# Quantised product with residual, LayerNorm and a top-2 expert feed-forward

A Trainium2 kernel in raw Bass, and a series of changes to it. Each change is traced through the code, then its result is given.

Five engine programs share hand-placed SBUF buffers and eight PSUM banks, and named semaphores alone order them. The sync engine loads `x`, context chunks and weights; the scalar engine quantises to 8-bit codes, and GpSimd centres the codes into bf16. The tensor engine transposes the codes, forms row and column sums, and multiplies the codes together with high and low parts of the zero-point terms; the vector engine scales the product into `xres`. LayerNorm and a three-way router then choose two experts per batch, and loops over the four batch-expert pairs run both feed-forward layers with operands split into high and low parts. `scratch`, the `w_slot[1]` region and the `act_hi`/`act_lo` region are reused by several phases, so waits must separate each phase's readers from the next writers.

## The inputs

The reference program's inputs, by name, type and shape:

~~~text
x: float32 [2, 512, 1024]
ctx_4096: float32 [2, 1024, 1024]
L0_xattn_x1_scale: float32 [1]
L0_xattn_x1_zp: float32 [1]
L0_xattn_x2_scale: float32 [1]
L0_xattn_x2_zp: float32 [1]
L0_ffn_gate_w: float32 [1025, 3]
L0_ffn_gate_b: float32 [3]
L0_ffn_w1: float32 [3, 1024, 1024]
L0_ffn_b1: float32 [3, 1024]
L0_ffn_w2: float32 [3, 1024, 1024]
L0_ffn_b2: float32 [3, 1024]
~~~

## The kernel

This version passes the check below.

~~~python
from contextlib import ExitStack
import concourse.bass as bass
from concourse import mybir
B, S, D = 2, 512, 1024
KC = 1024
P = 128
NE = 3
TOP_K = 2
VISION = int(S * 0.3)
LN_EPS = 1e-5
QC = 128.0
TT = S // P
KT = D // P
H = D // 2
PAIRS = B * TOP_K
UNITS = 4
CH = 4
RAW = 8
CTXN = B * KT
ALU = mybir.AluOpType
ACT = mybir.ActivationFunctionType
AX = mybir.AxisListType
F32 = mybir.dt.float32
F32R = mybir.dt.float32r
BF16 = mybir.dt.bfloat16
U8 = mybir.dt.uint8
I32 = mybir.dt.int32
ATT_BANK = [[0, 2, 6, 0], [2, 0, 4, 6]]
COL_BANK = [4, 6]
ROW_BANK = [6, 2]
Q1T_BANK = [6, 7, 6, 7, 4, 5, 4, 5]
B1T_BANK = 3
HT_BANK = [[4, 0], [4, 6]]
LOGIT_BANK = [6, 0]
RATIO_BANK = [7, 1]
TURN_BANK = 4
EXPERT_ACT = [ACT.Tanh, ACT.Gelu, ACT.Silu]
def build(nc, x, ctx_in, s1, z1, s2, z2, gate_w, gate_b, w1, b1, w2, b2, out):
    x_v = x.rearrange("b (t p) d -> (b t) p d", p=P)
    out_v = out.rearrange("b (t p) d -> (b t) p d", p=P)
    ctx_v = ctx_in.rearrange("b (k p) n -> (b k) p n", p=P)
    w1_v = w1.rearrange("e (k p) n -> p (e k) n", p=P)
    w2_v = w2.rearrange("e (k p) n -> p (e k) n", p=P)
    b1_v = b1.rearrange("e (f p) -> (e f) p", p=P)
    with ExitStack() as st:
        at = [(nc.sbuf_base + 63) // 64 * 64]
        def sb(name, shape, dt, offset=None):
            size = {F32: 4, F32R: 4, I32: 4, BF16: 2, U8: 1}[dt]
            for n in shape[1:]:
                size *= n
            here = at[0] if offset is None else offset
            if offset is None:
                at[0] += (size + 31) // 32 * 32
            return nc.alloc_sbuf_tensor_at(name, shape, dt, offset=here)
        def sem(name):
            return st.enter_context(nc.semaphore(name))
        w_hi, w_lo = [], []
        w_slot = []
        for i in range(2):
            w_slot.append(at[0])
            w_hi.append(sb(f"w_hi{i}", [P, KT, H], F32R))
            w_lo.append(sb(f"w_lo{i}", [P, KT, H], F32R))
        raw = sb("raw", [P, RAW, D], F32)
        xres = sb("xres", [P, B * TT, D], F32)
        hT_hi = sb("hT_hi", [P, KT, S], F32R)
        hT_lo = sb("hT_lo", [P, KT, S], F32R)
        act_at = at[0]
        act_hi = sb("act_hi", [P, KT, S], F32R)
        act_lo = sb("act_lo", [P, KT, S], F32R)
        hbuf = sb("hbuf", [P, 2, D], F32)
        b2row = hbuf[:, 0, :]
        scratch = sb("scratch", [P, 2, H], F32)
        lgT = scratch[0:8, 0, :]
        ctxq = [sb(f"ctxq{b}", [P, KT, D], BF16, act_at + b * KT * D * 2) for b in range(B)]
        o = w_slot[1]
        q1T = []
        for b in range(B):
            q1T.append(sb(f"q1T{b}", [P, KT, S], BF16, o)); o += KT * S * 2
        q1 = sb("q1", [P, 2, D], BF16, o); o += 2 * D * 2
        q1u = sb("q1u", [P, 2, D], U8, o); o += 2 * D
        ctxu = sb("ctxu", [P, 2, D], U8, o); o += 2 * D
        term_cols = sb("term_cols", [P, D], F32R, o); o += D * 4
        term_rows = sb("term_rows", [P, S], F32R, o); o += S * 4
        ident = sb("ident", [P, P], F32)
        ident_b = sb("ident_b", [P, P], BF16)
        ones = sb("ones", [P, P], F32)
        ones_b = sb("ones_b", [P, P], BF16)
        vis_text = sb("vis_text", [P, 2, TT], F32)
        gw = sb("gw", [P, KT, 4], F32)
        gw_parts = sb("gw_parts", [P, KT, 8], F32R)
        gw_last = sb("gw_last", [P, NE], F32)
        gb = sb("gb", [P, NE], F32)
        b1n = sb("b1n", [NE * KT, P], F32)
        b1T = sb("b1T", [P, NE * KT], F32)
        qp = sb("qp", [P, 4], F32)
        qc = sb("qc", [P, 8], F32)
        inv1, inv2, s12, d1, d2, cd, kd = (qc[:, i:i + 1] for i in range(7))
        q1_scale = sb("q1_scale", [P, B * TT], F32)
        q1_bias = sb("q1_bias", [P, B * TT], F32)
        bn = sb("bn", [P, TT, 2, 6], F32)
        mv = sb("mv", [P, TT, 2], F32)
        var = sb("var", [P, TT], F32)
        std = sb("std", [P, TT], F32)
        rt = sb("rt", [P, 3, TT], F32)
        rstd = sb("rstd", [P, TT], F32)
        absum = sb("absum", [P, B * TT], F32)
        vt = sb("vt", [P, 2, TT], F32)
        vts = sb("vts", [P, 2], F32)
        ratio = sb("ratio", [P, 3], F32)
        gbias = sb("gbias", [P, NE], F32)
        lg = sb("lg", [P, NE, TT], F32)
        ex = sb("ex", [P, NE, TT], F32)
        sc = sb("sc", [P, NE, TT], F32)
        sel = sb("sel", [P, 8, TT], F32)
        pick = sb("pick", [1, 8], F32)
        expert = sb("expert", [1, PAIRS], I32)
        gate = sb("gate", [P, PAIRS * TT], F32)
        ps = st.enter_context(nc.psum_tensor("ps", [P, 8, 512], F32))
        x_in = [sem(f"x_in{i}") for i in range(B * TT)]
        raw_in = [sem(f"raw_in{i}") for i in range(RAW)]
        small_in = sem("small_in")
        b2_in = sem("b2_in")
        raw_done = sem("raw_done")
        const_ready = sem("const_ready")
        qc_ready = sem("qc_ready")
        gw_ready = sem("gw_ready")
        rowsum_ps = sem("rowsum_ps")
        logitT_ps = sem("logitT_ps")
        logitT_ready = sem("logitT_ready")
        scales_in = sem("scales_in")
        dve_step = sem("dve_step")
        var_ready = sem("var_ready")
        std_ready = sem("std_ready")
        q1u_ready = sem("q1u_ready")
        q1_ready = sem("q1_ready")
        q1T_ps = sem("q1T_ps")
        q1T_ready = sem("q1T_ready")
        ctxq_ready = sem("ctxq_ready")
        attn_done = sem("attn_done")
        colsum_ps = sem("colsum_ps")
        row_full = sem("row_full")
        col_full = sem("col_full")
        row_term_ready = sem("row_term_ready")
        col_term_ready = sem("col_term_ready")
        q1_scale_ready = sem("q1_scale_ready")
        term_const = sem("term_const")
        term_hi = sem("term_hi")
        x1_ready = sem("x1_ready")
        h_ready = sem("h_ready")
        hT_ps = sem("hT_ps")
        hT_hi_ready = sem("hT_hi_ready")
        hT_lo_ready = sem("hT_lo_ready")
        abs_ready = sem("abs_ready")
        vt_ready = sem("vt_ready")
        ratio_ps = sem("ratio_ps")
        logit_ps = sem("logit_ps")
        exp_in = sem("exp_in")
        exp_ready = sem("exp_ready")
        sel_ready = sem("sel_ready")
        b1T_ps = sem("b1T_ps")
        b1T_ready = sem("b1T_ready")
        w_hi_ready = sem("w_hi_ready")
        g1_done = sem("g1_done")
        act_ready = sem("act_ready")
        act_lo_ready = sem("act_lo_ready")
        g2_done = sem("g2_done")
        y2_done = sem("y2_done")
        b2_used = sem("b2_used")
        out_done = [sem(f"out_done{b}") for b in range(B)]
        SMALL = 4
        def raw_chunk(n):
            return raw[:, n, :].rearrange("p (k n) -> p k n", k=2)
        block = st.enter_context(nc.Block())
        def store_results(eng, b):
            for m in range(2 * TT):
                eng.wait_ge(y2_done, (TOP_K * b + TOP_K - 1) * 2 * TT + m + 1)
                t, c = b * TT + m % TT, (m // TT) * H
                eng.dma_start(out_v[t, :, c:c + H], xres[:, t, c:c + H]).then_inc(out_done[b], 16)
            eng.wait_ge(out_done[b], 16 * 2 * TT)
        @block.sync
        def _(sp):
            def load_x(b):
                for i in range(b * TT, (b + 1) * TT):
                    sp.dma_start(xres[:, i, :], x_v[i]).then_inc(x_in[i], 16)
            def load_ctx(c):
                if c >= RAW:
                    sp.wait_ge(raw_done, c - RAW + 1)
                sp.dma_start(raw[:, c % RAW, :], ctx_v[c]).then_inc(raw_in[c % RAW], 16)
            load_x(0)
            with nc.allow_non_contiguous_dma(reason="small operands"):
                for i, a in enumerate((s1, z1, s2, z2)):
                    sp.dma_start(qp[:, i:i + 1], a.to_broadcast([P, 1])).then_inc(scales_in, 16)
                for c in range(KT):
                    load_ctx(c)
                load_x(1)
                sp.wait_ge(const_ready, 3)
                sp.dma_start(gw[:, :, 0:NE], gate_w[0:D, :].rearrange("(k p) e -> p k e", p=P)
                             ).then_inc(small_in, 16)
                sp.dma_start(gw_last[:], gate_w[D:D + 1, :].to_broadcast([P, NE])).then_inc(small_in, 16)
                sp.dma_start(gb[:], gate_b.rearrange("(a e) -> a e", a=1).to_broadcast([P, NE])
                             ).then_inc(small_in, 16)
                sp.dma_start(b1n[:], b1_v).then_inc(small_in, 16)
            for c in range(KT, CTXN):
                load_ctx(c)
            with sp.Fori(0, PAIRS) as p:
                sp.wait_ge(sel_ready, p + 1)
                e = sp.value_load(expert[0:1, bass.ds(p, 1)], min_val=0, max_val=NE - 1)
                for j in range(UNITS):
                    w_v = w1_v if j < 2 else w2_v
                    for g in range(CH):
                        n = CH * j + g
                        sp.wait_ge(raw_done, p * (UNITS * CH) + (CTXN + n - RAW + 1))
                        sp.dma_start(raw_chunk(n % RAW),
                                     w_v[:, bass.ds(e * KT + 2 * g, 2), (j % 2) * H:(j % 2 + 1) * H],
                                     ).then_inc(raw_in[n % RAW], 16)
                        if n == RAW:
                          sp.dma_start(b2row, b2[bass.ds(e, 1), :].to_broadcast([P, D])).then_inc(b2_in, 16)
            store_results(sp, 1)
        @block.gpsimd
        def _(pool):
            nc.gpsimd.memset(ones[:], 1.0).then_inc(const_ready, 1)
            nc.gpsimd.memset(ones_b[:], 1.0).then_inc(const_ready, 1)
            nc.gpsimd.memset(gw[:], 0.0).then_inc(const_ready, 1)
            pool.wait_ge(const_ready, 3)
            nc.gpsimd.affine_select(out=ident[:], in_=ones[:], compare_op=ALU.is_equal, fill=0.0, base=0,
                                    pattern=[[-1, P]], channel_multiplier=1).then_inc(const_ready, 1)
            nc.gpsimd.affine_select(out=ident_b[:], in_=ones_b[:], compare_op=ALU.is_equal, fill=0.0, base=0,
                                    pattern=[[-1, P]], channel_multiplier=1).then_inc(const_ready, 1)
            nc.gpsimd.affine_select(out=vis_text[:, 0, :], in_=ones[:, 0:TT], compare_op=ALU.is_ge, fill=0.0,
                                    base=VISION - 1, pattern=[[-P, TT]], channel_multiplier=-1
                                    ).then_inc(const_ready, 1)
            nc.gpsimd.affine_select(out=vis_text[:, 1, :], in_=ones[:, 0:TT], compare_op=ALU.is_ge, fill=0.0,
                                    base=-VISION, pattern=[[P, TT]], channel_multiplier=1
                                    ).then_inc(const_ready, 1)
            nc.gpsimd.memset(term_cols[:].bitcast(F32), 0.0).then_inc(term_const, 1)
            nc.gpsimd.memset(term_rows[:].bitcast(F32), 0.0).then_inc(term_const, 1)
            pool.wait_ge(term_const, 2)
            for i in (0, 32):
                nc.gpsimd.memset(term_rows[i:i + 1, :].bitcast(F32), 1.0).then_inc(term_const, 1)
                nc.gpsimd.memset(term_cols[64 + i:65 + i, :].bitcast(F32), 1.0).then_inc(term_const, 1)
            pool.wait_ge(term_const, 6)
            def centre_ctx(c):
                pool.wait_ge(raw_done, c + 1)
                nc.gpsimd.tensor_scalar(ctxq[c // KT][:, c % KT, :], ctxu[:, c % 2, :], -QC, 1.0,
                                        ALU.add, ALU.mult).then_inc(ctxq_ready, 1)
            def centre_q1(i):
                pool.wait_ge(q1u_ready, i + 1)
                if i >= 2:
                    pool.wait_ge(q1T_ps, i - 1)
                nc.gpsimd.tensor_scalar(q1[:, i % 2, :], q1u[:, i % 2, :], -QC, 1.0,
                                        ALU.add, ALU.mult).then_inc(q1_ready, 1)
            centre_q1(0)
            centre_q1(1)
            centre_ctx(0)
            centre_ctx(1)
            centre_q1(2)
            centre_q1(3)
            for k in range(2, KT + 4):
                centre_ctx(k)
            for t in range(TT):
                centre_q1(TT + t)
                centre_ctx(KT + TT + t)
            pool.wait_ge(ctxq_ready, B * KT)
            pool.wait_ge(attn_done, TT)
            full = scratch[:].rearrange("p a n -> p (a n)")
            pool.wait_ge(row_full, 2)
            nc.gpsimd.tensor_copy(term_rows[64:97, :], scratch[64:97, 0, :]).then_inc(term_hi, 1)
            pool.wait_ge(term_hi, 1)
            nc.gpsimd.tensor_tensor(term_rows[96:97, :], scratch[96:97, 0, :], term_rows[96:97, :].bitcast(F32),
                                    ALU.subtract).then_inc(row_term_ready, 1)
            pool.wait_ge(row_term_ready, 2)
            pool.wait_ge(col_full, 4)
            nc.gpsimd.tensor_copy(term_cols[0:33, :], full[0:33]).then_inc(term_hi, 1)
            pool.wait_ge(term_hi, 2)
            nc.gpsimd.tensor_tensor(term_cols[32:33, :], full[32:33], term_cols[32:33, :].bitcast(F32),
                                    ALU.subtract).then_inc(col_term_ready, 1)
            store_results(pool, 0)
        @block.scalar
        def _(act):
            def sqrt_var(i, a, z):
                act.wait_ge(var_ready, i)
                nc.scalar.activation(std[:, a:z], var[:, a:z], ACT.Sqrt).then_inc(std_ready, 1)
            def quant_ctx(c):
                act.wait_ge(raw_in[c % RAW], 16 * (c // RAW + 1))
                if c >= 2:
                    act.wait_ge(ctxq_ready, c - 1)
                nc.scalar.activation(ctxu[:, c % 2, :], raw[:, c % RAW, :], ACT.Identity,
                                     bias=qp[:, 3:4], scale=inv2).then_inc(raw_done, 1)
            def quant_x(i):
                act.wait_ge(q1_scale_ready, min(i // 2, 2) + 1)
                if i >= 2:
                    act.wait_ge(q1_ready, i - 1)
                nc.scalar.activation(q1u[:, i % 2, :], xres[:, i, :], ACT.Identity,
                                     bias=q1_bias[:, i:i + 1], scale=q1_scale[:, i:i + 1]).then_inc(q1u_ready, 1)
            def full_row_term(b):
                act.wait_ge(rowsum_ps, b + 1)
                if b:
                    act.wait_ge(row_term_ready, b)
                nc.scalar.activation(scratch[64:97, 0, :], ps[64:97, ROW_BANK[b], :], ACT.Identity,
                                     bias=cd[64:97], scale=d2[64:97]).then_inc(row_full, 1)
            def full_col_term(b):
                act.wait_ge(colsum_ps, b + 1)
                if b:
                    act.wait_ge(col_term_ready, b)
                for c in range(2):
                    nc.scalar.activation(scratch[0:33, c, :], ps[0:33, COL_BANK[b] + c, :], ACT.Copy,
                                         scale=d1[0:33]).then_inc(col_full, 1)
            def split_h(b, t):
                i = b * TT + t
                act.wait_ge(h_ready, i + 1)
                if i:
                    act.wait_ge(abs_ready, i)
                junk = scratch[:].rearrange("p a n -> p (a n)") if b else raw[:, 0, :]
                nc.scalar.activation(junk, hbuf[:, t % 2, :], ACT.Abs,
                                     accum_out=absum[:, i:i + 1]).then_inc(abs_ready, 1)
                act.wait_ge(hT_ps, i + 1)
                for c in range(2):
                    nc.scalar.activation(hT_hi[:, 4 * c:4 * c + 4, t * P:(t + 1) * P],
                                         ps[:, HT_BANK[b][t % 2] + c, :].rearrange("p (k s) -> p k s", k=4),
                                         ACT.Copy).then_inc(hT_hi_ready, 1)
            def gate_logits(b):
                act.wait_ge(logitT_ps, b + 1)
                if b == 0:
                    act.wait_ge(col_term_ready, B)
                nc.scalar.activation(lgT, ps[0:8, LOGIT_BANK[b], :], ACT.Copy).then_inc(logitT_ready, 1)
            def gate_exp(b):
                act.wait_ge(exp_in, b + 1)
                nc.scalar.activation(ex[:], lg[:], ACT.Exp).then_inc(exp_ready, 1)
            nc.scalar.preload_act_table(ACT.Sqrt)
            def load_q1T(t):
                act.wait_ge(q1T_ps, TT + t + 1)
                nc.scalar.activation(q1T[1][:, :, t * P:(t + 1) * P],
                                     ps[:, Q1T_BANK[TT + t], :].bitcast(BF16).rearrange("p (k s) -> p k s", k=KT),
                                     ACT.Copy).then_inc(q1T_ready, 1)
            sqrt_var(1, 0, 2)
            quant_x(0)
            quant_x(1)
            quant_ctx(0)
            sqrt_var(2, 2, 4)
            quant_ctx(1)
            quant_x(2)
            quant_x(3)
            for k in range(2, KT):
                quant_ctx(k)
            full_row_term(0)
            full_col_term(0)
            quant_ctx(KT)
            quant_ctx(KT + 1)
            sqrt_var(3, 0, TT)
            quant_ctx(KT + 2)
            quant_ctx(KT + 3)
            quant_x(4)
            quant_ctx(KT + 4)
            quant_x(5)
            quant_ctx(KT + 5)
            load_q1T(0)
            quant_x(6)
            quant_ctx(KT + 6)
            load_q1T(1)
            quant_x(7)
            quant_ctx(KT + 7)
            load_q1T(2)
            load_q1T(3)
            sqrt_var(4, 0, 3)
            full_row_term(1)
            full_col_term(1)
            split_h(0, 0)
            sqrt_var(5, 3, 4)
            for t in range(1, TT):
                split_h(0, t)
            nc.scalar.preload_act_table(ACT.Exp)
            gate_logits(0)
            gate_exp(0)
            def w_hi_chunk(n_of_p, p, n):
                u, g = n // CH, n % CH
                act.wait_ge(raw_in[n % RAW], p * (16 * UNITS * CH // RAW) + 16 * (CTXN // RAW + n // RAW + 1))
                if g == 0 and n_of_p is not None:
                    act.wait_ge(*n_of_p)
                nc.scalar.activation(w_hi[u % 2][:, 2 * g:2 * g + 2, :], raw_chunk(n % RAW), ACT.Copy
                                     ).then_inc(w_hi_ready, 1)
            for g in range(CH):
                w_hi_chunk(None, 0, g)
            with act.Fori(0, B) as b:
                for s in range(TOP_K):
                    p = b * TOP_K + s
                    e = act.value_load(expert[0:1, bass.ds(p, 1)], min_val=0, max_val=NE - 1)
                    for ee in range(NE):
                        with act.If(e == ee):
                            nc.scalar.preload_act_table(EXPERT_ACT[ee])
                            for f in range(KT):
                                j, g = f // TT, f % TT
                                act.wait_ge(g1_done, p * KT + f + 1)
                                if f >= 2:
                                    act.wait_ge(act_lo_ready, p * KT + f - 1)
                                bias = b1T[:, ee * KT + f:ee * KT + f + 1]
                                nc.scalar.activation(scratch[:, f % 2, :], ps[:, f % 2, :], EXPERT_ACT[ee],
                                                     bias=bias)
                                nc.scalar.activation(act_hi[:, f, :], ps[:, f % 2, :], EXPERT_ACT[ee],
                                                     bias=bias).then_inc(act_ready, 1)
                                w_hi_chunk((g1_done, p * KT + (TT if j else 1)), p, CH * (j + 1) + g)
                    for g in range(CH):
                        w_hi_chunk((g1_done, p * KT + 2 * TT), p, CH * 3 + g)
                    if s == 0:
                        for g in range(CH):
                            w_hi_chunk((g2_done, p * KT + TT), p, CH * 4 + g)
                    else:
                        with act.If(b == 0):
                            sqrt_var(6, 0, TT)
                            for t in range(TT):
                                split_h(1, t)
                            gate_logits(1)
                            gate_exp(1)
                            for g in range(CH):
                                w_hi_chunk((g2_done, 2 * KT - TT), 1, CH * 4 + g)
        @block.vector
        def _(dve):
            steps = [0]
            def then(ins):
                steps[0] += 1
                ins.then_inc(dve_step, 1)
                dve.wait_ge(dve_step, steps[0])
            V = nc.vector
            def tile_stats(b, t, src):
                for c in range(2):
                    last = V.bn_stats(bn[:, t, c, :], src[:, c * H:(c + 1) * H])
                then(last)
                then(V.bn_aggr(mv[:, t, :], bn[:, t].rearrange("p a s -> p (a s)")))
            def var_out(a, z):
                V.tensor_scalar(var[:, a:z], mv[:, a:z, 1], LN_EPS, None, ALU.add).then_inc(var_ready, 1)
            def rsqrt(i, a, z):
                r0, r1, r2 = (rt[:, j, a:z] for j in range(3))
                dve.wait_ge(std_ready, i)
                then(V.reciprocal(r0, std[:, a:z]))
                then(V.tensor_tensor(r1, r0, var[:, a:z], ALU.mult))
                then(V.tensor_tensor(r2, r1, r0, ALU.mult))
                then(V.tensor_scalar(r1, r2, -0.5, 1.5, ALU.mult, ALU.add))
                then(V.tensor_tensor(rstd[:, a:z], r1, r0, ALU.mult))
            def q1_scales(b, a, z):
                scale, bias = q1_scale[:, b * TT + a:b * TT + z], q1_bias[:, b * TT + a:b * TT + z]
                then(V.tensor_scalar(scale, rstd[:, a:z], inv1, None, ALU.mult))
                then(V.tensor_tensor(bias, scale, mv[:, a:z, 0], ALU.mult))
                V.tensor_scalar(bias, bias, -1.0, qp[:, 1:2], ALU.mult, ALU.add).then_inc(q1_scale_ready, 1)
            def x_stats(b, t):
                dve.wait_ge(x_in[b * TT + t], 16)
                tile_stats(b, t, xres[:, b * TT + t, :])
            def load_q1T(t):
                dve.wait_ge(q1T_ps, t + 1)
                V.tensor_copy(q1T[0][:, :, t * P:(t + 1) * P],
                              ps[:, Q1T_BANK[t], :].bitcast(BF16).rearrange("p (k s) -> p k s", k=KT)
                              ).then_inc(q1T_ready, 1)
            def split_terms():
                full = scratch[:].rearrange("p a n -> p (a n)")
                dve.wait_ge(term_const, 6)
                dve.wait_ge(row_full, 1)
                then(V.tensor_copy(term_rows[64:97, :], scratch[64:97, 0, :]))
                V.tensor_tensor(term_rows[96:97, :], scratch[96:97, 0, :], term_rows[96:97, :].bitcast(F32),
                                ALU.subtract).then_inc(row_term_ready, 1)
                dve.wait_ge(col_full, 2)
                then(V.tensor_copy(term_cols[0:33, :], full[0:33]))
                V.tensor_tensor(term_cols[32:33, :], full[32:33], term_cols[32:33, :].bitcast(F32),
                                ALU.subtract).then_inc(col_term_ready, 1)
            def attn_add(b, t):
                i = b * TT + t
                dve.wait_ge(attn_done, i + 1)
                for c in range(2):
                    xt = xres[:, i, c * H:(c + 1) * H]
                    last = V.scalar_tensor_tensor(out=xt, in0=ps[:, ATT_BANK[b][t] + c, :], scalar=s12, in1=xt,
                                                  op0=ALU.mult, op1=ALU.add)
                last.then_inc(x1_ready, 1)
            def x1_stats(b, t):
                i = b * TT + t
                dve.wait_ge(x1_ready, i + 1)
                tile_stats(b, t, xres[:, i, :])
            def h_tile(b, t):
                i = b * TT + t
                if b and t == 0:
                    dve.wait_ge(b2_used, TOP_K * TT)
                if t >= 2:
                    dve.wait_ge(hT_ps, i - 1)
                    dve.wait_ge(abs_ready, i - 1)
                V.tensor_scalar(hbuf[:, t % 2, :], xres[:, i, :], mv[:, t, 0:1], rstd[:, t:t + 1],
                                ALU.subtract, ALU.mult).then_inc(h_ready, 1)
            def h_lo(b, t):
                i = b * TT + t
                for c in range(2):
                    dve.wait_ge(hT_hi_ready, 2 * i + c + 1)
                    V.tensor_tensor(hT_lo[:, 4 * c:4 * c + 4, t * P:(t + 1) * P],
                                    ps[:, HT_BANK[b][t % 2] + c, :].rearrange("p (k s) -> p k s", k=4),
                                    hT_hi[:, 4 * c:4 * c + 4, t * P:(t + 1) * P].bitcast(F32),
                                    ALU.subtract).then_inc(hT_lo_ready, 1)
            def router_bias(b):
                dve.wait_ge(abs_ready, (b + 1) * TT)
                ab = absum[:, b * TT:(b + 1) * TT]
                V.tensor_tensor(vt[:, 0, :], vis_text[:, 0, :], ab, ALU.mult).then_inc(vt_ready, 1)
                V.tensor_tensor(vt[:, 1, :], vis_text[:, 1, :], ab, ALU.mult).then_inc(vt_ready, 1)
                dve.wait_ge(ratio_ps, b + 1)
                then(V.tensor_reduce(vts[:], ps[:, RATIO_BANK[b], 0:2 * TT].rearrange("p (a t) -> p a t", a=2),
                                     AX.X, ALU.add))
                then(V.tensor_scalar(ratio[:, 0:1], vts[:, 0:1], 1.0 / (VISION * D), 1e-8, ALU.mult, ALU.add))
                then(V.reciprocal(ratio[:, 1:2], ratio[:, 0:1]))
                then(V.tensor_scalar(ratio[:, 2:3], vts[:, 1:2], 1.0 / ((S - VISION) * D), ratio[:, 1:2],
                                     ALU.mult, ALU.mult))
                then(V.scalar_tensor_tensor(out=gbias[:], in0=gw_last[:], scalar=ratio[:, 2:3], in1=gb[:],
                                            op0=ALU.mult, op1=ALU.add))
            def choose(b):
                dve.wait_ge(logit_ps, b + 1)
                lps = ps[:, TURN_BANK, 0:8 * TT].rearrange("p (t e) -> p e t", e=8)
                for e in range(NE):
                    last = V.tensor_scalar(sc[:, e, :], lps[:, e, :], gbias[:, e:e + 1], None, ALU.add)
                then(last)
                for e in range(NE):
                    last = V.tensor_tensor(sc[:, e, :], lps[:, 4 + e, :], sc[:, e, :], ALU.add)
                then(last)
                top, low, mid, a, c = (sel[:, i, :] for i in range(5))
                then(V.tensor_tensor(a, sc[:, 0, :], sc[:, 1, :], ALU.max))
                then(V.tensor_tensor(top, a, sc[:, 2, :], ALU.max))
                for e in range(NE):
                    last = V.tensor_tensor(lg[:, e, :], sc[:, e, :], top, ALU.subtract)
                last.then_inc(exp_in, 1)
                dve.wait_ge(exp_ready, b + 1)
                V.tensor_tensor(a, ex[:, 0, :], ex[:, 1, :], ALU.max)
                then(V.tensor_tensor(c, ex[:, 0, :], ex[:, 1, :], ALU.min))
                V.tensor_tensor(low, c, ex[:, 2, :], ALU.min)
                then(V.tensor_tensor(top, a, ex[:, 2, :], ALU.max))
                one = lambda i: pick[0:1, i:i + 1]
                e0 = lambda e: ex[0:1, e, 0:1]
                V.tensor_tensor(one(0), e0(0), top[0:1, 0:1], ALU.is_lt)
                V.tensor_tensor(one(1), e0(1), top[0:1, 0:1], ALU.is_lt)
                V.tensor_tensor(one(2), e0(1), low[0:1, 0:1], ALU.is_le)
                then(V.tensor_tensor(one(3), e0(2), low[0:1, 0:1], ALU.is_le))
                V.scalar_tensor_tensor(out=expert[0:1, 2 * b:2 * b + 1], in0=one(1), scalar=1.0, in1=one(0),
                                       op0=ALU.add, op1=ALU.mult).then_inc(sel_ready, 1)
                V.scalar_tensor_tensor(out=one(4), in0=one(1), scalar=1.0, in1=one(0),
                                       op0=ALU.add, op1=ALU.mult)
                then(V.scalar_tensor_tensor(out=one(5), in0=one(3), scalar=2.0, in1=one(2),
                                            op0=ALU.mult, op1=ALU.max))
                then(V.tensor_tensor(one(6), one(4), one(5), ALU.add))
                V.tensor_scalar(expert[0:1, 2 * b + 1:2 * b + 2], one(6), -1.0, 3.0, ALU.mult, ALU.add
                                ).then_inc(sel_ready, 1)
            def gate_values(b):
                top, _, mid, a, c, d, e, f = (sel[:, i, :] for i in range(8))
                V.tensor_tensor(mid, a, ex[:, 2, :], ALU.min)
                then(V.tensor_tensor(d, ex[:, 0, :], ex[:, 1, :], ALU.add))
                then(V.tensor_tensor(e, d, ex[:, 2, :], ALU.add))
                V.tensor_tensor(mid, mid, c, ALU.max)
                then(V.reciprocal(f, e))
                V.tensor_tensor(top, top, f, ALU.mult)
                then(V.tensor_tensor(mid, mid, f, ALU.mult))
                then(V.tensor_tensor(a, top, mid, ALU.add))
                then(V.tensor_scalar(c, a, 1e-8, None, ALU.add))
                then(V.reciprocal(a, c))
                V.tensor_tensor(gate[:, 8 * b:8 * b + 4], top, a, ALU.mult)
                then(V.tensor_tensor(gate[:, 8 * b + 4:8 * b + 8], mid, a, ALU.mult))
            def w_lo_chunk(p, n):
                u, g = n // CH, n % CH
                dve.wait_ge(w_hi_ready, p * (UNITS * CH) + n + 1)
                V.tensor_tensor(w_lo[u % 2][:, 2 * g:2 * g + 2, :], raw_chunk(n % RAW),
                                w_hi[u % 2][:, 2 * g:2 * g + 2, :].bitcast(F32), ALU.subtract
                                ).then_inc(raw_done, 1)
            def dve_constants():
                dve.wait_ge(scales_in, 16 * 4)
                V.reciprocal(inv1, qp[:, 0:1])
                V.reciprocal(inv2, qp[:, 2:3])
                V.tensor_tensor(s12, qp[:, 0:1], qp[:, 2:3], ALU.mult)
                V.tensor_scalar(d1, qp[:, 1:2], -1.0, QC, ALU.mult, ALU.add)
                then(V.tensor_scalar(d2, qp[:, 3:4], -1.0, QC, ALU.mult, ALU.add))
                then(V.tensor_scalar(kd, d1, float(KC), None, ALU.mult))
                V.tensor_tensor(cd, kd, d2, ALU.mult).then_inc(qc_ready, 1)
            def gate_weights():
                dve.wait_ge(small_in, 16 * SMALL)
                then(V.tensor_copy(gw_parts[:, :, 0:4], gw[:]))
                V.tensor_tensor(gw_parts[:, :, 4:8], gw[:], gw_parts[:, :, 0:4].bitcast(F32), ALU.subtract
                                ).then_inc(gw_ready, 1)
            x_stats(0, 0)
            x_stats(0, 1)
            var_out(0, 2)
            dve_constants()
            rsqrt(1, 0, 2)
            q1_scales(0, 0, 2)
            x_stats(0, 2)
            x_stats(0, 3)
            var_out(2, 4)
            rsqrt(2, 2, 4)
            q1_scales(0, 2, 4)
            for t in range(TT):
                load_q1T(t)
            for t in range(3):
                x_stats(1, t)
            split_terms()
            x_stats(1, 3)
            var_out(0, TT)
            gate_weights()
            rsqrt(3, 0, TT)
            q1_scales(1, 0, TT)
            for t in range(3):
                attn_add(0, t)
                x1_stats(0, t)
            var_out(0, 3)
            rsqrt(4, 0, 3)
            h_tile(0, 0)
            h_tile(0, 1)
            attn_add(0, 3)
            x1_stats(0, 3)
            var_out(3, 4)
            dve.wait_ge(b1T_ps, 1)
            V.tensor_copy(b1T[:], ps[:, B1T_BANK, 0:NE * KT]).then_inc(b1T_ready, 1)
            h_lo(0, 0)
            rsqrt(5, 3, 4)
            h_tile(0, 2)
            h_lo(0, 1)
            h_tile(0, 3)
            h_lo(0, 2)
            router_bias(0)
            h_lo(0, 3)
            choose(0)
            attn_add(1, 0)
            gate_values(0)
            attn_add(1, 1)
            x1_stats(1, 0)
            for g in range(CH):
                w_lo_chunk(0, g)
            x1_stats(1, 1)
            attn_add(1, 2)
            x1_stats(1, 2)
            attn_add(1, 3)
            x1_stats(1, 3)
            var_out(0, TT)
            with dve.Fori(0, B) as b:
                for s in range(TOP_K):
                    p = b * TOP_K + s
                    for f in range(KT):
                        dve.wait_ge(act_ready, p * KT + f + 1)
                        V.tensor_tensor(act_lo[:, f, :], scratch[:, f % 2, :], act_hi[:, f, :].bitcast(F32),
                                        ALU.subtract).then_inc(act_lo_ready, 1)
                        w_lo_chunk(p, CH * (f // TT + 1) + f % TT)
                        if f >= TT:
                            t = f - TT
                            if t == 0:
                                dve.wait_ge(b2_in, p * 16 + 16)
                                dve.wait_ge(act_lo_ready, p * KT + f)
                            xt = xres[:, bass.ds(b * TT + t, 1), :].rearrange("p a n -> p (a n)")
                            V.scalar_tensor_tensor(out=xt, in0=b2row, scalar=gate[:, bass.ds(p * TT + t, 1)],
                                                   in1=xt, op0=ALU.mult, op1=ALU.add).then_inc(b2_used, 1)
                    def result(m):
                        if m == 0:
                            dve.wait_ge(b2_used, p * TT + TT)
                        dve.wait_ge(g2_done, p * KT + m + 1)
                        c = (m // TT) * H
                        xt = xres[:, bass.ds(b * TT + m % TT, 1), c:c + H].rearrange("p a n -> p (a n)")
                        V.scalar_tensor_tensor(out=xt, in0=ps[:, 2 + m % 2, :],
                                               scalar=gate[:, bass.ds(p * TT + m % TT, 1)],
                                               in1=xt, op0=ALU.mult, op1=ALU.add).then_inc(y2_done, 1)
                    if s == 0:
                        for m in range(TT):
                            w_lo_chunk(p, CH * 3 + m)
                            result(m)
                        for g in range(CH):
                            w_lo_chunk(p, CH * 4 + g)
                            result(TT + g)
                    else:
                        with dve.If(b == 0):
                            rsqrt(6, 0, TT)
                            h_tile(1, 0)
                            h_tile(1, 1)
                        w_lo_chunk(p, CH * 3)
                        result(0)
                        with dve.If(b == 0):
                            h_tile(1, 2)
                            h_lo(1, 0)
                            h_tile(1, 3)
                            h_lo(1, 1)
                        w_lo_chunk(p, CH * 3 + 1)
                        result(1)
                        with dve.If(b == 0):
                            h_lo(1, 2)
                            h_lo(1, 3)
                        w_lo_chunk(p, CH * 3 + 2)
                        w_lo_chunk(p, CH * 3 + 3)
                        result(2)
                        with dve.If(b == 0):
                            router_bias(1)
                            choose(1)
                            gate_values(1)
                        result(3)
                        for g in range(CH):
                            with dve.If(b == 0):
                                w_lo_chunk(1, CH * 4 + g)
                            result(TT + g)
        @block.tensor
        def _(pe):
            T = nc.tensor
            def transpose_q1(i):
                pe.wait_ge(q1_ready, i + 1)
                if i < TT:
                    if i >= 2:
                        pe.wait_ge(q1T_ready, i - 1)
                elif i < TT + 2:
                    pe.wait_ge(col_full, 2)
                else:
                    pe.wait_ge(q1T_ready, i - 1)
                bank = ps[:, Q1T_BANK[i], :].bitcast(BF16)
                for k in range(KT):
                    last = T.transpose(bank[:, k * P:(k + 1) * P], q1[:, i % 2, k * P:(k + 1) * P], ident_b[:])
                last.then_inc(q1T_ps, 1)
            def row_sums(b):
                pe.wait_ge(q1T_ready, b * TT + TT)
                for k in range(KT):
                    last = T.matmul(ps[:, ROW_BANK[b], :], ones_b[:], q1T[b][:, k, :],
                                    start=k == 0, stop=k == KT - 1)
                last.then_inc(rowsum_ps, 1)
            def column_sums(b, k):
                pe.wait_ge(ctxq_ready, b * KT + k + 1)
                for c in range(2):
                    last = T.matmul(ps[:, COL_BANK[b] + c, :], ones_b[:], ctxq[b][:, k, c * H:(c + 1) * H],
                                    start=k == 0, stop=k == KT - 1)
                if k == KT - 1:
                    last.then_inc(colsum_ps, 1)
            def codes_product(b, t, k):
                for c in range(2):
                    T.matmul(ps[:, ATT_BANK[b][t] + c, :], q1T[b][:, k, t * P:(t + 1) * P],
                             ctxq[b][:, k, c * H:(c + 1) * H], start=k == 0, stop=False)
            def add_terms(b, t):
                pe.wait_ge(row_term_ready, b + 1)
                pe.wait_ge(col_term_ready, b + 1)
                for c in range(2):
                    last = T.matmul(ps[:, ATT_BANK[b][t] + c, :], term_rows[:, t * P:(t + 1) * P],
                                    term_cols[:, c * H:(c + 1) * H], start=False, stop=True)
                last.then_inc(attn_done, 1)
            def transpose_h(b, t):
                i = b * TT + t
                pe.wait_ge(h_ready, i + 1)
                if t >= 2:
                    pe.wait_ge(hT_lo_ready, 2 * (i - 1))
                for k in range(KT):
                    last = T.transpose(ps[:, HT_BANK[b][t % 2] + k // 4, (k % 4) * P:(k % 4 + 1) * P],
                                       hbuf[:, t % 2, k * P:(k + 1) * P], ident[:])
                last.then_inc(hT_ps, 1)
            def gate_product(b, t):
                pe.wait_ge(hT_lo_ready, 2 * (b * TT + t) + 2)
                tok = slice(t * P, (t + 1) * P)
                n = 0
                for k in range(KT):
                    for h in (hT_hi, hT_lo):
                        last = T.matmul(ps[0:8, LOGIT_BANK[b], tok], gw_parts[:, k, :], h[:, k, tok],
                                        start=n == 0, stop=n == 2 * KT - 1)
                        n += 1
                if t == TT - 1:
                    last.then_inc(logitT_ps, 1)
            def sum_abs(b):
                pe.wait_ge(vt_ready, 2 * b + 2)
                T.matmul(ps[:, RATIO_BANK[b], 0:2 * TT], ones[:], vt[:].rearrange("p a t -> p (a t)"),
                         start=True, stop=True).then_inc(ratio_ps, 1)
            def gate_turn(b):
                pe.wait_ge(logitT_ready, b + 1)
                for t in range(TT):
                    last = T.transpose(ps[:, TURN_BANK, 8 * t:8 * t + 8], lgT[:, t * P:(t + 1) * P], ident[0:8, 0:8])
                last.then_inc(logit_ps, 1)
            pe.wait_ge(const_ready, 7)
            transpose_q1(0)
            transpose_q1(1)
            for k in range(KT):
                column_sums(0, k)
                if k < 2:
                    pe.wait_ge(q1T_ready, 2)
                codes_product(0, 0, k)
                codes_product(0, 1, k)
                if k in (1, 2):
                    transpose_q1(k + 1)
                if k == 5:
                    row_sums(0)
            pe.wait_ge(row_full, 1)
            for k in range(KT):
                codes_product(0, 2, k)
            for t in range(3):
                add_terms(0, t)
            pe.wait_ge(x1_ready, 1)
            for k in range(KT):
                codes_product(0, 3, k)
            add_terms(0, 3)
            transpose_q1(4)
            transpose_q1(5)
            pe.wait_ge(x1_ready, 3)
            for k in range(5):
                column_sums(1, k)
            transpose_q1(6)
            transpose_q1(7)
            row_sums(1)
            for k in range(5, KT):
                column_sums(1, k)
            pe.wait_ge(small_in, 16 * SMALL)
            T.transpose(ps[:, B1T_BANK, 0:NE * KT], b1n[:], ident[0:NE * KT, 0:NE * KT]).then_inc(b1T_ps, 1)
            transpose_h(0, 0)
            pe.wait_ge(x1_ready, 4)
            transpose_h(0, 1)
            pe.wait_ge(row_full, 2)
            pe.wait_ge(b1T_ready, 1)
            for k in range(KT):
                codes_product(1, 0, k)
            transpose_h(0, 2)
            pe.wait_ge(gw_ready, 1)
            pe.wait_ge(col_full, 4)
            gate_product(0, 0)
            gate_product(0, 1)
            transpose_h(0, 3)
            sum_abs(0)
            gate_product(0, 2)
            gate_product(0, 3)
            gate_turn(0)
            for k in range(KT):
                codes_product(1, 1, k)
            add_terms(1, 0)
            add_terms(1, 1)
            pe.wait_ge(exp_in, 1)
            for t in range(2, TT):
                for k in range(KT):
                    codes_product(1, t, k)
                add_terms(1, t)
            pe.wait_ge(x1_ready, TT + 2)
            with pe.Fori(0, B) as b:
                for s in range(TOP_K):
                    p = b * TOP_K + s
                    for f in range(KT):
                        j, g = f // TT, f % TT
                        if f >= 2:
                            pe.wait_ge(act_ready, p * KT + f - 1)
                        n = 0
                        fs = slice(g * P, (g + 1) * P)
                        for k in range(KT):
                            if g == 0 and k % 2 == 0:
                                pe.wait_ge(raw_done, p * (UNITS * CH) + (CTXN + CH * j + k // 2 + 1))
                            for w, h in ((w_hi, hT_hi), (w_hi, hT_lo), (w_lo, hT_hi)):
                                last = T.matmul(ps[:, f % 2, :], w[j][:, k, fs], h[:, k, :],
                                                start=n == 0, stop=n == 3 * KT - 1)
                                n += 1
                        last.then_inc(g1_done, 1)
                    for m in range(2 * TT):
                        j, t = m // TT, m % TT
                        if m >= 2:
                            pe.wait_ge(y2_done, p * KT + m - 1)
                        n = 0
                        tok = slice(t * P, (t + 1) * P)
                        for k in range(KT):
                            if t == 0 and k % 2 == 0:
                                pe.wait_ge(raw_done, p * (UNITS * CH) + (CTXN + CH * (2 + j) + k // 2 + 1))
                            if m == 0:
                                pe.wait_ge(act_lo_ready, p * KT + k + 1)
                            for a, w in ((act_hi, w_hi), (act_hi, w_lo), (act_lo, w_hi)):
                                last = T.matmul(ps[:, 2 + m % 2, :], a[:, k, tok], w[j][:, k, :],
                                                start=n == 0, stop=n == 3 * KT - 1)
                                n += 1
                        last.then_inc(g2_done, 1)
                        if s == 1 and m < 3:
                            with pe.If(b == 0):
                                if m < 2:
                                    transpose_h(1, 2 * m)
                                    transpose_h(1, 2 * m + 1)
                                if m:
                                    gate_product(1, 2 * m - 2)
                                    gate_product(1, 2 * m - 1)
                                if m == 2:
                                    sum_abs(1)
                                    gate_turn(1)
_INS = ["x", "ctx_4096", "L0_xattn_x1_scale", "L0_xattn_x1_zp", "L0_xattn_x2_scale", "L0_xattn_x2_zp",
        "L0_ffn_gate_w", "L0_ffn_gate_b", "L0_ffn_w1", "L0_ffn_b1", "L0_ffn_w2", "L0_ffn_b2"]
def kernel(**inputs):
    import numpy as np
    import concourse.bacc as bacc
    from concourse.bass_utils import run_bass_kernel_spmd
    nc = bacc.Bacc("TRN2", target_bir_lowering=False, num_devices=1)
    arrays, args = {}, []
    for name in _INS:
        a = np.ascontiguousarray(inputs[name])
        arrays[f"in_{name}_dram"] = a
        args.append(nc.dram_tensor(f"in_{name}_dram", a.shape, mybir.dt.from_np(a.dtype), kind="ExternalInput").ap())
    out = nc.dram_tensor("out_0_dram", (B, S, D), F32, kind="ExternalOutput").ap()
    build(nc, *args, out)
    r = run_bass_kernel_spmd(nc, [arrays], core_ids=[0])
    return r.results[0]["out_0_dram"]
~~~

## The check

Each version is built for the chip and then run in the instruction-level simulator with its race detector on. The run must end, and the outputs must be finite and agree with the reference within bounds. A version can fail by a data race (a PSUM bank conflict among them), a semaphore race, a deadlock, NaN or inf, wrong values, a read of memory that it has not written, or a refusal by the build. The simulator fills memory that was never written with NaN and refuses most reads of bytes that still belong to an earlier tile.

## Change 1, to the kernel above

~~~diff
--- before.py
+++ after.py
@@ -538,14 +538,14 @@
                 V.tensor_scalar(expert[0:1, 2 * b + 1:2 * b + 2], one(6), -1.0, 3.0, ALU.mult, ALU.add
                                 ).then_inc(sel_ready, 1)
             def gate_values(b):
-                top, _, mid, a, c, d, e, f = (sel[:, i, :] for i in range(8))
+                top, low, mid, a, c = (sel[:, i, :] for i in range(5))
                 V.tensor_tensor(mid, a, ex[:, 2, :], ALU.min)
-                then(V.tensor_tensor(d, ex[:, 0, :], ex[:, 1, :], ALU.add))
-                then(V.tensor_tensor(e, d, ex[:, 2, :], ALU.add))
+                then(V.tensor_tensor(a, ex[:, 0, :], ex[:, 1, :], ALU.add))
                 V.tensor_tensor(mid, mid, c, ALU.max)
-                then(V.reciprocal(f, e))
-                V.tensor_tensor(top, top, f, ALU.mult)
-                then(V.tensor_tensor(mid, mid, f, ALU.mult))
+                then(V.tensor_tensor(c, a, ex[:, 2, :], ALU.add))
+                then(V.reciprocal(a, c))
+                V.tensor_tensor(top, top, a, ALU.mult)
+                then(V.tensor_tensor(mid, mid, a, ALU.mult))
                 then(V.tensor_tensor(a, top, mid, ALU.add))
                 then(V.tensor_scalar(c, a, 1e-8, None, ALU.add))
                 then(V.reciprocal(a, c))
~~~

The change computes the gate normalisation in `gate_values` with `a` and `c` as temporaries instead of the separate `sel` slices `d`, `e` and `f`. Two things are to be checked: whether each rewrite of `a` and `c` comes after the last read of its earlier value by the `mid` instructions, and whether every result read from `a` and `c` has been completed under a `dve_step` wait.

`gate_values` opens with `V.tensor_tensor(mid, a, ex[:, 2, :], ALU.min)`, which reads `a` and is not wrapped in `then`, so no wait stands between it and the next instruction. The next instruction, `then(V.tensor_tensor(a, ex[:, 0, :], ex[:, 1, :], ALU.add))`, writes the same slice, and `then` waits after its instruction, not in front of it. In `gate_values(0)` the last `dve_step` wait before that write belongs to `one(6)` in `choose(0)`. The second `expert` write, the two instructions of `attn_add(1, 0)` and the read of `a` all come later. The write of `a` is therefore unordered with the read. `V.tensor_tensor(mid, mid, c, ALU.max)` and the next write of `c` repeat the fault, later in the program.

The new sums and the reciprocal are each inside `then`, so every read of a new `a` or `c` follows a completion wait; that place holds.

The Trainium skill, page "VectorE: DVE Perf Modes", reports stale data on this engine for a read after a write, not for this direction. The race detector's rule is what breaks, at the first write of `a`.

Verdict: it fails with a data race.

Result: the version failed with a data race.

~~~text
RaceCondition: Single-core race (core 0)
WRITE(sel_99) without proper synchronization with prior op READ(sel_99) which is DVE instruction #147, but this WRITE is only synchronized with DVE instructions through #143.
Prior Instruction I-1395 : DVE TensorTensor out=[dt.float32@sel_99_set+8:[[32, 128], [1, 4]]] in=[dt.float32@sel_99_set+12:[[32, 128], [1, 4]], dt.float32@ex_97_set+8:[[12, 128], [1, 4]]] op=AluOpType.min 
Current Instruction I-1396 : DVE TensorTensor out=[dt.float32@sel_99_set+12:[[32, 128], [1, 4]]] in=[dt.float32@ex_97_set:[[12, 128], [1, 4]], dt.float32@ex_97_set+4:[[12, 128], [1, 4]]] op=AluOpType.add  update:S[dve_step]++1
~~~

## Change 2, to the kernel above

~~~diff
--- before.py
+++ after.py
@@ -268,7 +268,6 @@
             pool.wait_ge(term_hi, 1)
             nc.gpsimd.tensor_tensor(term_rows[96:97, :], scratch[96:97, 0, :], term_rows[96:97, :].bitcast(F32),
                                     ALU.subtract).then_inc(row_term_ready, 1)
-            pool.wait_ge(row_term_ready, 2)
             pool.wait_ge(col_full, 4)
             nc.gpsimd.tensor_copy(term_cols[0:33, :], full[0:33]).then_inc(term_hi, 1)
             pool.wait_ge(term_hi, 2)
@@ -538,14 +537,14 @@
                 V.tensor_scalar(expert[0:1, 2 * b + 1:2 * b + 2], one(6), -1.0, 3.0, ALU.mult, ALU.add
                                 ).then_inc(sel_ready, 1)
             def gate_values(b):
-                top, _, mid, a, c, d, e, f = (sel[:, i, :] for i in range(8))
+                top, low, mid, a, c = (sel[:, i, :] for i in range(5))
                 V.tensor_tensor(mid, a, ex[:, 2, :], ALU.min)
-                then(V.tensor_tensor(d, ex[:, 0, :], ex[:, 1, :], ALU.add))
-                then(V.tensor_tensor(e, d, ex[:, 2, :], ALU.add))
+                then(V.tensor_tensor(a, ex[:, 0, :], ex[:, 1, :], ALU.add))
                 V.tensor_tensor(mid, mid, c, ALU.max)
-                then(V.reciprocal(f, e))
-                V.tensor_tensor(top, top, f, ALU.mult)
-                then(V.tensor_tensor(mid, mid, f, ALU.mult))
+                then(V.tensor_tensor(c, a, ex[:, 2, :], ALU.add))
+                then(V.reciprocal(a, c))
+                V.tensor_tensor(top, top, a, ALU.mult)
+                then(V.tensor_tensor(mid, mid, a, ALU.mult))
                 then(V.tensor_tensor(a, top, mid, ALU.add))
                 then(V.tensor_scalar(c, a, 1e-8, None, ALU.add))
                 then(V.reciprocal(a, c))
~~~

The change removes GpSimd's `row_term_ready` wait between its row and column splits, and makes `gate_values` use `a` and `c` as temporaries in place of `d`, `e` and `f`. Two things are to be checked: whether later writers of `scratch` rows 64 to 96 remain ordered after GpSimd's row split, and whether each overwrite of `a` and `c` follows the last read of its earlier value.

GpSimd's row split reads `scratch[64:97, 0, :]` and raises `row_term_ready` to 2. The next scalar writes to rows 64 to 96 of `scratch` are the expert activations, behind `g1_done` 1. The tensor engine raises `g1_done` after `add_terms(1, 0)`, which itself waits for `row_term_ready` 2, so those writers stay ordered. GpSimd's following column copy covers partitions 0 to 32, while the row subtraction before it covers only partition 96. The first place holds without the removed wait.

In `gate_values` the bare `V.tensor_tensor(mid, a, ex[:, 2, :], ALU.min)` reads `a`. Directly behind it, `then(V.tensor_tensor(a, ex[:, 0, :], ex[:, 1, :], ALU.add))` overwrites `a`; its `dve_step` wait comes after the write. The last earlier `dve_step` wait in `gate_values(0)`'s path is the one behind `one(6)` in `choose(0)`, four vector instructions before the write. Nothing shows the read finished, so the write of `a` races with it.

The write of `c` right behind `V.tensor_tensor(mid, mid, c, ALU.max)` has the same fault and comes later in the program. The detector stops at `a`.

Verdict: it fails with a data race.

Result: the version failed with a data race.

~~~text
RaceCondition: Single-core race (core 0)
WRITE(sel_99) without proper synchronization with prior op READ(sel_99) which is DVE instruction #147, but this WRITE is only synchronized with DVE instructions through #143.
Prior Instruction I-1394 : DVE TensorTensor out=[dt.float32@sel_99_set+8:[[32, 128], [1, 4]]] in=[dt.float32@sel_99_set+12:[[32, 128], [1, 4]], dt.float32@ex_97_set+8:[[12, 128], [1, 4]]] op=AluOpType.min 
Current Instruction I-1395 : DVE TensorTensor out=[dt.float32@sel_99_set+12:[[32, 128], [1, 4]]] in=[dt.float32@ex_97_set:[[12, 128], [1, 4]], dt.float32@ex_97_set+4:[[12, 128], [1, 4]]] op=AluOpType.add  update:S[dve_step]++1
~~~

## Change 3, to the kernel above

~~~diff
--- before.py
+++ after.py
@@ -263,17 +263,17 @@
             pool.wait_ge(ctxq_ready, B * KT)
             pool.wait_ge(attn_done, TT)
             full = scratch[:].rearrange("p a n -> p (a n)")
+            pool.wait_ge(col_full, 4)
+            nc.gpsimd.tensor_copy(term_cols[0:33, :], full[0:33]).then_inc(term_hi, 1)
+            pool.wait_ge(term_hi, 1)
+            nc.gpsimd.tensor_tensor(term_cols[32:33, :], full[32:33], term_cols[32:33, :].bitcast(F32),
+                                    ALU.subtract).then_inc(col_term_ready, 1)
+            pool.wait_ge(col_term_ready, 2)
             pool.wait_ge(row_full, 2)
             nc.gpsimd.tensor_copy(term_rows[64:97, :], scratch[64:97, 0, :]).then_inc(term_hi, 1)
-            pool.wait_ge(term_hi, 1)
+            pool.wait_ge(term_hi, 2)
             nc.gpsimd.tensor_tensor(term_rows[96:97, :], scratch[96:97, 0, :], term_rows[96:97, :].bitcast(F32),
                                     ALU.subtract).then_inc(row_term_ready, 1)
-            pool.wait_ge(row_term_ready, 2)
-            pool.wait_ge(col_full, 4)
-            nc.gpsimd.tensor_copy(term_cols[0:33, :], full[0:33]).then_inc(term_hi, 1)
-            pool.wait_ge(term_hi, 2)
-            nc.gpsimd.tensor_tensor(term_cols[32:33, :], full[32:33], term_cols[32:33, :].bitcast(F32),
-                                    ALU.subtract).then_inc(col_term_ready, 1)
             store_results(pool, 0)
         @block.scalar
         def _(act):
@@ -287,7 +287,7 @@
                 nc.scalar.activation(ctxu[:, c % 2, :], raw[:, c % RAW, :], ACT.Identity,
                                      bias=qp[:, 3:4], scale=inv2).then_inc(raw_done, 1)
             def quant_x(i):
-                act.wait_ge(q1_scale_ready, min(i // 2, 2) + 1)
+                act.wait_ge(q1_scale_ready, i // 2 + 1)
                 if i >= 2:
                     act.wait_ge(q1_ready, i - 1)
                 nc.scalar.activation(q1u[:, i % 2, :], xres[:, i, :], ACT.Identity,
@@ -320,13 +320,10 @@
                                          ACT.Copy).then_inc(hT_hi_ready, 1)
             def gate_logits(b):
                 act.wait_ge(logitT_ps, b + 1)
-                if b == 0:
-                    act.wait_ge(col_term_ready, B)
-                nc.scalar.activation(lgT, ps[0:8, LOGIT_BANK[b], :], ACT.Copy).then_inc(logitT_ready, 1)
+                nc.scalar.activation(lgT[b], ps[0:8, LOGIT_BANK[b], :], ACT.Copy).then_inc(logitT_ready, 1)
             def gate_exp(b):
                 act.wait_ge(exp_in, b + 1)
                 nc.scalar.activation(ex[:], lg[:], ACT.Exp).then_inc(exp_ready, 1)
-            nc.scalar.preload_act_table(ACT.Sqrt)
             def load_q1T(t):
                 act.wait_ge(q1T_ps, TT + t + 1)
                 nc.scalar.activation(q1T[1][:, :, t * P:(t + 1) * P],
~~~

The change makes GpSimd split the column terms before the row terms, edits the `quant_x` threshold, indexes `lgT` by batch in `gate_logits`, and drops its `col_term_ready` wait and a table preload. Two things are to be checked: whether `q1_scale_ready` is raised often enough for `i // 2 + 1` in every `quant_x` call, and whether `lgT[b]` has the shape of the logits copied into it.

The vector program calls `q1_scales` three times, with `(0, 0, 2)`, `(0, 2, 4)` and `(1, 0, TT)`, and each call ends in one `.then_inc(q1_scale_ready, 1)`. The count ends at 3. `quant_x(0)` to `quant_x(5)` ask for 1, 1, 2, 2, 3, 3, but `quant_x(6)` and `quant_x(7)` ask for 4. The scalar engine would stop for good at `quant_x(6)`, and GpSimd's `centre_q1(6)` behind it at `q1u_ready` 7. This deadlock needs a running program. The dropped `col_term_ready` wait would also let `gate_logits(0)` write `scratch` rows that GpSimd may still be reading through `full[0:33]`.

`lgT` is defined once, as `scratch[0:8, 0, :]`: 8 partitions, 512 columns, no batch dimension. In `gate_logits(0)` the index in `lgT[b]` uses up the partition dimension, and the 512 columns become the leading one. The activation's source `ps[0:8, LOGIT_BANK[b], :]` has 8 partitions against that 512. Both run-time faults lie behind this one, because the activation is checked while the scalar block is built. The version is refused there.

Verdict: the build refuses it.

Result: the version was refused by the build.

~~~text
AssertionError: activation partition size mismatch: AP[0] has 512 partitions, AP[1] has 8 partitions
  line 873, in kernel: build(nc, *args, out)
  line 278, in build: @block.scalar
  line 369, in _: gate_logits(0)
  line 323, in gate_logits: nc.scalar.activation(lgT[b], ps[0:8, LOGIT_BANK[b], :], ACT.Copy).then_inc(logitT_ready, 1)
~~~
